# A change to a kernel

A Trainium2 kernel in raw Bass. Each change is traced through the code before it is run; then its result is given, and at the end why.

## The inputs

From the reference program:

~~~python
kernel_name = 'mk_audio_tower_d2_tok_audfeat1024_r4_c1dc9d'
~~~

The reference program's inputs, by name, type and shape:

~~~text
x: float32 [8, 512, 375]
L0_tok_W: float32 [64, 256]
L0_tok_b: float32 [256]
L0_tok_alpha: float32 [1]
L0_attn_W_in: float32 [3072, 256]
L0_attn_b_in: float32 [3072]
L0_attn_W_out: float32 [256, 1024]
L0_attn_b_out: float32 [256]
L0_ffn_gate_w: float32 [16, 256]
L0_ffn_gate_bias: float32 [16]
L0_ffn_w1: float32 [16, 128, 256]
L0_ffn_w2: float32 [16, 256, 128]
L0_ffn_w3: float32 [16, 128, 256]
L0_ffn_ws1: float32 [128, 256]
L0_ffn_ws2: float32 [256, 128]
L0_ffn_ws3: float32 [128, 256]
L1_attn_Wq: float32 [256, 256]
L1_attn_Wk: float32 [256, 256]
L1_attn_Wv: float32 [256, 256]
L1_attn_Wbeta: float32 [256, 16]
L1_attn_b_beta: float32 [16]
L1_attn_Wo: float32 [256, 256]
L1_attn_b_o: float32 [256]
L1_attn_ln_g: float32 [256]
L1_attn_ln_b: float32 [256]
L1_ffn_gate_W: float32 [8, 256]
L1_ffn_w1_e: float32 [8, 256, 1024]
L1_ffn_w3_e: float32 [8, 256, 1024]
L1_ffn_w2_e: float32 [8, 1024, 256]
L1_ffn_w1_s: float32 [8, 256, 128]
L1_ffn_w3_s: float32 [8, 256, 128]
L1_ffn_w2_s: float32 [8, 128, 256]
~~~

## The kernel

This version passes the check below. Parts that the changes do not touch are left out, as marked.

~~~python
import numpy as np
import concourse.bass as bass
from concourse import mybir
from contextlib import ExitStack
F32 = mybir.dt.float32
ALU = mybir.AluOpType
ACT = mybir.ActivationFunctionType
AX = mybir.AxisListType
B, L, N = 8, 512, 375
D, DK = 256, 64
P = 125
TB = N // P
TT = B * TB
LC = L // 128
DC = D // 128
NH, HD = 16, 64
HP = NH // 2
UW = 3 * 2 * HD
E0, F0 = 16, 128
E1, F1 = 8, 1024
FC1 = F1 // 128
H1, D1 = 16, 16
GT = 4
GN = GT * P
NG = TT // GT
EPS = 1e-5
SCALE = HD ** -0.5
MASKED = -1e30
BIG = 3e38
PRIMED = dict(x_free=2, tok_free=2, xt_ready=2, pj_read=2, rope_ready=2, masked=2, exped=2, ptT_ready=1,
              o_normed=1, oT_ready=2, hid0_ready=2, hid1_ready=2, y0_added=2, y1_added=2, stage_copied=2,
              u_made=2, vs_ready=1, beta_ready=1, scanned=2, scan_out=1, l1_added=3)
def wait_apart(eng, sem, value, unused):
    eng.wait_ge(sem, value)
    eng.sem_inc(unused, 1)
class Count:
    def __init__(self, eng, sem):
        self.eng, self.sem, self.base, self.n, self.outer = eng, sem, 0, 0, []
    def enter(self, it, per):
        self.outer.append((self.base, self.n))
        self.base, self.n = self.base + self.n + it * per, 0
    def leave(self, times, per):
        assert self.n == per, (self.n, per)
        base, n = self.outer.pop()
        self.base, self.n = base, n + times * per
    def __call__(self, ins, apart=None):
        ins.then_inc(self.sem, 1)
        self.n += 1
        if apart:
            wait_apart(self.eng, self.sem, self.base + self.n, apart)
        else:
            self.eng.wait_ge(self.sem, self.base + self.n)
def build(nc, x, dct, tok_w, tok_b, tok_alpha, w_in, b_in, w_out, b_out, sincos, mask, ident_in,
          gate0_w, gate0_b, ffn0_w, tri0, l1_w, l1_wk, l1_b_beta, l1_wo, l1_rows, gate1_w, ffn1_w, out):
    ctx = ExitStack()
    with ctx:
        def sb(name, shape):
            return ctx.enter_context(nc.sbuf_tensor(name, shape, F32))
        def sem(name):
            return ctx.enter_context(nc.semaphore(name))
        bank = [ctx.enter_context(nc.psum_tensor(f"bank{i}", [128, 512], F32)) for i in range(8)]
        Hs = sb("hidden", [P, TT, D])
        XN = sb("normed", [P, TT, D])
        XT = sb("normed_T", [128, DC, B * N])
        ident = sb("ident", [128, 128])
        stage = sb("norm_stage", [P, 2, D])
# ... lines 67 to 74 left out
        bout_rows = sb("bout_rows", [P, D])
        l1rows = sb("l1_rows", [P, 3, D])
        comb0 = sb("comb0", [P, TT, E0 + 1])
        gates1 = sb("gates1", [P, TT, E1 + 1])
        g0w = sb("gate0_w", [128, DC, E0])
        g1w = sb("gate1_w", [128, DC, E1])
        g0b = sb("gate0_b", [P, E0])
        tri = sb("tri", [P, E0, E0])
        small = sb("small", [P, 6, TT * E0])
        AR = 22600
        arena = sb("arena", [128, AR])
# ... lines 86 to 88 left out
            def take(self, parts, *dims):
                n = int(np.prod(dims))
                v = arena[0:parts, self.at:self.at + n]
                self.at += n
                assert self.at <= AR, self.at
                if len(dims) > 1:
                    names = "abcde"[:len(dims)]
                    v = v.rearrange(f"p ({' '.join(names)}) -> p {' '.join(names)}",
                                    **{k: d for k, d in zip(names[1:], dims[1:])})
                return v
# ... lines 99 to 123 left out
        on = xn_flat[:, HP * UW:HP * UW + TB * D * 4].rearrange("p (t a h d) -> p t a h d", t=TB, a=HP, h=2)
# ... lines 125 to 141 left out
        oo = a.take(128, 2, DC, N)
        ztmp = a.take(P, 2, D)
        a = Arena()
        fw = a.take(128, 2, 3 * DC * F1)
        fhid = a.take(128, 2, FC1, GN)
        fsg = a.take(128, 2, GN)
        oT1 = sb("heads_T", [128, HP, N])
        S = {}
        def s(name):
            if name not in S:
                S[name] = sem(name)
            return S[name]
        phase_done = s("phase_done")
        block = ctx.enter_context(nc.Block())
        def barrier(eng, k):
            eng.drain().then_inc(phase_done, 1)
            eng.wait_ge(phase_done, 5 * k)
        @block.sync
        def _(sp):
            for name, n in PRIMED.items():
                sp.sem_inc(s(name), n)
            sp.dma_start(cT, dct).then_inc(s("load_tok"), 16)
            sp.dma_start(tokw, tok_w).then_inc(s("load_tok"), 16)
            sp.dma_start(ident[:, :], ident_in).then_inc(s("load_tok"), 16)
            sp.dma_start(alpha[:, :], tok_alpha.partition_broadcast(P)).then_inc(s("load_tok"), 16)
            sp.dma_start(alpha_b[:, :], tok_b.partition_broadcast(P)).then_inc(s("load_tok"), 16)
            sp.dma_start(bout_rows[:, :], b_out.partition_broadcast(P)).then_inc(s("load_rows"), 16)
            sp.dma_start(l1rows[:, :, :], l1_rows.partition_broadcast(P)).then_inc(s("load_rows"), 16)
            sp.dma_start(g0b[:, :], gate0_b.partition_broadcast(P)).then_inc(s("load_rows"), 16)
            sp.dma_start(tri[:, :, :], tri0.partition_broadcast(P)).then_inc(s("load_rows"), 16)
            sp.dma_start(g0w[:, :, :], gate0_w).then_inc(s("load_rows"), 16)
            sp.dma_start(g1w[:, :, :], gate1_w).then_inc(s("load_rows"), 16)
            with sp.Fori(0, B // 2) as bb:
                for j in range(2):
                    sp.wait_ge(s("x_free"), 2 * bb + j + 1)
                    sp.dma_start(xbuf[:, j], x[bass.ds(2 * bb + j, 1)].rearrange("o (c p) n -> p (o c) n", p=128))\
                        .then_inc(s(f"x_ready{j}"), 16)
            barrier(sp, 1)
            sp.dma_start(win, w_in).then_inc(s("load_attn"), 16)
            sp.dma_start(bin_rows, b_in.partition_broadcast(P)).then_inc(s("load_attn"), 16)
            sp.dma_start(wout, w_out).then_inc(s("load_attn"), 16)
            sp.dma_start(cs, sincos).then_inc(s("load_attn"), 16)
            sp.dma_start(mk, mask).then_inc(s("load_attn"), 16)
            barrier(sp, 2)
            barrier(sp, 3)
            for i in range(2):
                sp.dma_start(w13[:, i], ffn0_w[i, :, 0:4 * F0]).then_inc(s(f"w0_ready{i}"), 16)
                sp.dma_start(w2[:, i], ffn0_w[i, :, 4 * F0:4 * F0 + D]).then_inc(s(f"w0_ready{i}"), 16)
            with sp.Fori(1, E0 // 2) as ee:
                for i in range(2):
                    sp.wait_ge(s("y0_ready"), (2 * ee + i - 1) * 2 * NG)
                    sp.dma_start(w13[:, i], ffn0_w[bass.ds(2 * ee + i, 1), :, 0:4 * F0].rearrange("o p n -> p (o n)"))\
                        .then_inc(s(f"w0_ready{i}"), 16)
                    sp.dma_start(w2[:, i], ffn0_w[bass.ds(2 * ee + i, 1), :, 4 * F0:4 * F0 + D].rearrange("o p n -> p (o n)"))\
                        .then_inc(s(f"w0_ready{i}"), 16)
            sp.wait_ge(s("y0_ready"), (E0 - 1) * 2 * NG)
            sp.dma_start(w13[:, 0], ffn0_w[E0, :, 0:4 * F0]).then_inc(s("w0_ready0"), 16)
            sp.dma_start(w2[:, 0], ffn0_w[E0, :, 4 * F0:4 * F0 + D]).then_inc(s("w0_ready0"), 16)
            barrier(sp, 4)
            sp.dma_start(lraw, l1_w).then_inc(s("load_l1"), 16)
            sp.dma_start(lwo, l1_wo).then_inc(s("load_l1"), 16)
            sp.dma_start(l1w[:, :, 0, :], l1_wk).then_inc(s("load_l1"), 16)
            sp.dma_start(bbeta, l1_b_beta).then_inc(s("load_l1"), 16)
            barrier(sp, 5)
            barrier(sp, 6)
            barrier(sp, 7)
            for i in range(2):
                sp.dma_start(fw[:, i], ffn1_w[i]).then_inc(s(f"w1_ready{i}"), 16)
            with sp.Fori(1, E1 // 2) as ee:
                for i in range(2):
                    sp.wait_ge(s("y1_ready"), (2 * ee + i - 1) * 2 * NG)
                    sp.dma_start(fw[:, i], ffn1_w[bass.ds(2 * ee + i, 1)].rearrange("o p n -> p (o n)"))\
                        .then_inc(s(f"w1_ready{i}"), 16)
            sp.wait_ge(s("y1_ready"), (E1 - 1) * 2 * NG)
            sp.dma_start(fw[:, 0], ffn1_w[E1]).then_inc(s("w1_ready0"), 16)
            barrier(sp, 8)
            sp.dma_start(out.rearrange("(t p) d -> p t d", p=P), Hs[:, :, :]).then_inc(s("stored"), 16)
            sp.wait_ge(s("stored"), 16)
        @block.tensor
        def _(pe):
            def transpose_normed(k):
                with pe.Fori(0, TT // 2) as tt:
                    for i in range(2):
                        g = k * TT + 2 * tt + i
                        pe.wait_ge(s("stage_ready"), g + 1)
                        pe.wait_ge(s("xt_ready"), g + 1)
                        for c in range(DC):
                            m = pe.transpose(bank[4 + i][:, c * P:(c + 1) * P], stage[:, i, c * 128:(c + 1) * 128],
                                             ident[0:P, 0:P])
                        m.then_inc(s("turned"), 1)
            def gate_scores(w, e, sem_name):
                for t in range(TT):
                    for c in range(DC):
                        m = pe.matmul(bank[0][0:P, t * e:(t + 1) * e], XT[:, c, t * P:(t + 1) * P], w[:, c, :],
                                      start=(c == 0), stop=(c == DC - 1))
                m.then_inc(s(sem_name), 1)
# ... lines 238 to 368 left out
                            m.then_inc(s(f"y{k}_ready"), 1)
            transpose_normed(1)
            pe.wait_ge(s("xt_ready"), 2 * TT + 2)
            pe.wait_ge(s("load_rows"), 96)
            gate_scores(g0w, E0, "gate0_made")
            def w0_1(i, c, f):
                return w13[:, i, 0, c, :]
# ... lines 376 to 382 left out
            with pe.Fori(0, E0 // 2) as ee:
                for i in range(2):
                    wait_apart(pe, s(f"w0_ready{i}"), 32 * ee + 32, s("unused"))
                    feed_forward(0, E0, 1, 2 * ee + i, i, w0_1, w0_3, w0_2, hid0)
            pe.wait_ge(s("w0_ready0"), 32 * (E0 // 2) + 32)
# ... lines 388 to 408 left out
            transpose_normed(3)
            pe.wait_ge(s("xt_ready"), 4 * TT + 2)
            gate_scores(g1w, E1, "gate1_made")
            barrier(pe, 7)
            fwv = fw.rearrange("p i (w n) -> p i w n", w=3)
            f13 = fwv[:, :, 0:2, :].rearrange("p i w (c n) -> p i w c n", c=DC)
            f2 = fwv[:, :, 2, :].rearrange("p i (f n) -> p i f n", f=FC1)
            def w1_1(i, c, f):
                return f13[:, i, 0, c, f * 128:(f + 1) * 128]
            def w1_3(i, c, f):
                return f13[:, i, 1, c, f * 128:(f + 1) * 128]
            def w1_2(i, f):
                return f2[:, i, f, :]
            def hid1(j, f):
                return fhid[:, j, f, :]
            with pe.Fori(0, E1 // 2) as ee:
                for i in range(2):
                    wait_apart(pe, s(f"w1_ready{i}"), 16 * ee + 16, s("unused"))
                    feed_forward(1, E1, FC1, 2 * ee + i, i, w1_1, w1_3, w1_2, hid1)
            pe.wait_ge(s("w1_ready0"), 16 * (E1 // 2) + 16)
            feed_forward(1, E1, FC1, E1, 0, w1_1, w1_3, w1_2, hid1)
            barrier(pe, 8)
        @block.scalar
        def _(act):
            def copy_turned(k):
                act.wait_ge(s("var_ready"), (k + 1) * (TT // 2))
                act.activation(sd[:, :], mv[:, :, 1], ACT.Sqrt, bias=eps[:, 0:1]).then_inc(s("sd_ready"), 1)
                with act.Fori(0, TT // 2) as tt:
                    for i in range(2):
                        act.wait_ge(s("turned"), k * TT + 2 * tt + i + 1)
                        act.activation(XT[:, :, bass.ds((2 * tt + i) * P, P)],
                                       bank[4 + i][:, 0:DC * P].rearrange("p (c n) -> p c n", c=DC),
                                       ACT.Copy).then_inc(s("xt_ready"), 1)
            act.wait_ge(s("eps_ready"), 1)
            barrier(act, 1)
# ... lines 444 to 474 left out
            def silus(k, fc, e, sgv):
                with act.Fori(0, NG // 2) as gg:
                    for j in range(2):
                        for f in range(fc):
                            n = (e * NG + 2 * gg + j) * fc + f
                            r = f % 2 if fc > 1 else j
                            act.wait_ge(s(f"up{k}_made"), n + 1)
                            act.wait_ge(s(f"hid{k}_ready"), n + 1)
                            act.activation(sgv[:, r, :], bank[r][:, 0:GN], ACT.Silu).then_inc(s(f"silu{k}"), 1)
# ... lines 484 to 493 left out
            with act.Fori(0, B) as b:
                for c in range(DC):
                    act.wait_ge(s("l1_made1"), DC * b + c + 1)
                    act.wait_ge(s("u_made"), DC * b + c + 1)
                    act.activation(vsb[:, c, :], bank[1][:, 0:N], ACT.Copy).then_inc(s("vs_ready"), 1)
                    act.wait_ge(s("l1_made2"), DC * b + c + 1)
                    act.wait_ge(s("scanned"), DC * b + c + 1)
# ... lines 501 to 507 left out
            act.wait_ge(s("gate1_max"), 1)
            act.activation(small[:, 1, 0:TT * E1], small[:, 0, 0:TT * E1], ACT.Exp).then_inc(s("gate1_exp"), 1)
            barrier(act, 7)
            with act.Fori(0, E1 // 2) as ee:
                for i in range(2):
                    silus(1, FC1, 2 * ee + i, fsg)
            silus(1, FC1, E1, fsg)
            barrier(act, 8)
        @block.gpsimd
        def _(pool):
            chain = Count(pool, s("pool_step"))
            pool.memset(eps[:, :], EPS).then_inc(s("eps_ready"), 1)
            barrier(pool, 1)
            barrier(pool, 2)
            pool.wait_ge(s("load_rows"), 96)
            pool.memset(qT[:, :, :, :], 0.0).then_inc(s("q_zero"), 1)
            pool.memset(vv[:, :, :, :, HD:HD + 1], 1.0).then_inc(s("q_zero"), 1)
            def rope(b, hp, par):
                for t in range(TB):
                    n = (b * HP + hp) * TB + t
                    r = (par + t) % 2
                    pool.wait_ge(s("roped"), n + 1)
                    pool.tensor_tensor(rk[:, par, t, :, 0:32], mcos[:, r, :, 1, :], msin[:, r, :, 0, :], ALU.add)
                    pool.tensor_tensor(rk[:, par, t, :, 32:64], mcos[:, r, :, 0, :], msin[:, r, :, 1, :],
                                       ALU.subtract).then_inc(s("rope_ready"), 1)
            with pool.Fori(0, B) as b:
                pool.wait_ge(s("pj_read"), b * HP * TB + 2)
                pool.tensor_copy(xtb, XT[:, :, bass.ds(b * N, N)]).then_inc(s("xtb_ready"), 1)
                for t in range(TB):
                    ins = pool.tensor_tensor(Hs[:, bass.ds(b * TB + t, 1), :].rearrange("p o d -> p (o d)"),
                                             Hs[:, bass.ds(b * TB + t, 1), :].rearrange("p o d -> p (o d)"),
                                             bout_rows[:, :], ALU.add)
                ins.then_inc(s("bout_added"), 1)
                rope(b, 0, 0)
                rope(b, 1, 1)
                with pool.Fori(0, HP // 2 - 1) as hh:
                    for i in range(2):
                        rope(b, 2 * hh + (2 + i), i)
            barrier(pool, 3)
            barrier(pool, 4)
            with pool.Fori(0, TT // 2) as tt:
                for i in range(2):
                    pool.wait_ge(s("stage_ready"), 2 * TT + 2 * tt + i + 1)
                    pool.tensor_copy(XN[:, bass.ds(2 * tt + i, 1), :].rearrange("p o d -> p (o d)"), stage[:, i, :])\
                        .then_inc(s("stage_copied"), 1)
            barrier(pool, 5)
            barrier(pool, 6)
            barrier(pool, 7)
            barrier(pool, 8)
        @block.vector
        def _(v):
            chain = Count(v, s("dve_step"))
            def tile(buf, g):
                return buf[:, bass.ds(g, 1), :].rearrange("p o d -> p (o d)")
            def variances(src, sem_name):
                with v.Fori(0, TT // 2) as tt:
                    chain.enter(tt, 3)
                    for i in range(2):
                        st = v.bn_stats(stats[:, i, :], tile(src, 2 * tt + i))
                        if i == 0:
                            st.then_inc(s("dve_step"), 1)
                            chain.n += 1
                    chain(st, apart=s("unused"))
                    for i in range(2):
                        ag = v.bn_aggr(pair[:, i, :], stats[:, i, :])
                    chain(ag)
                    v.tensor_copy(mv[:, bass.ds(2 * tt, 2), :], pair[:, :, :]).then_inc(s(sem_name), 1)
                chain.leave(TT // 2, 3)
            def normalise(k, src, extra_wait=None):
                variances(src, "var_ready")
                v.wait_ge(s("sd_ready"), k + 1)
                chain(v.reciprocal(rstd[:, :], sd[:, :]))
                with v.Fori(0, TT // 2) as tt:
                    for i in range(2):
                        g = 2 * tt + i
                        v.wait_ge(s("xt_ready"), k * TT + g + 1)
                        if extra_wait:
                            v.wait_ge(s(extra_wait), g + 1)
                        v.tensor_scalar(stage[:, i, :], tile(src, g), mv[:, bass.ds(g, 1), 0], rstd[:, bass.ds(g, 1)],
                                        ALU.subtract, ALU.mult).then_inc(s("stage_ready"), 1)
            v.wait_ge(s("load_tok"), 80)
            v.wait_ge(s("cw_made"), 1)
# ... lines 590 to 593 left out
            with v.Fori(0, B // 2) as bb:
                for i in range(2 * TB):
                    g = 2 * TB * bb + i
                    v.wait_ge(s("tok_made"), g + 1)
                    v.scalar_tensor_tensor(tile(Hs, g), bank[i % 2][0:P, 0:D], alpha[:, 0:1], alpha_b[:, :],
                                           ALU.mult, ALU.add).then_inc(s("tok_free"), 1)
            v.wait_ge(s("tok_free"), TT + 2)
            barrier(v, 1)
# ... lines 602 to 670 left out
            chain.leave(B, HP)
            barrier(v, 3)
            normalise(1, Hs)
            v.wait_ge(s("load_rows"), 96)
            def top(src, e, out_ap, keep_n, big_a, big_b, T):
                si = src.unsqueeze(3).to_broadcast([P, T, e, e])
                sj = src.unsqueeze(2).to_broadcast([P, T, e, e])
                tr = tri[:, 0:e, 0:e].unsqueeze(1).to_broadcast([P, T, e, e])
                chain(v.tensor_tensor(big_a, sj, si, ALU.is_equal))
                chain(v.tensor_tensor(big_a, big_a, tr, ALU.mult))
                chain(v.tensor_tensor(big_b, sj, si, ALU.is_gt))
                chain(v.tensor_tensor(big_a, big_a, big_b, ALU.add))
                chain(v.tensor_reduce(out_ap, big_a, AX.X, ALU.add))
                chain(v.tensor_scalar(out_ap, out_ap, float(keep_n), None, ALU.is_lt))
            def sm3(k, e):
                return small[:, k, 0:TT * e].rearrange("p (t e) -> p t e", e=e)
            v.wait_ge(s("gate0_sig"), 1)
# ... lines 688 to 704 left out
            chain(v.memset(comb0[:, :, E0:E0 + 1], 1.0))
            def experts(k, fc, e, sgv, hidden, gate):
                with v.Fori(0, NG // 2) as gg:
                    for j in range(2):
                        for f in range(fc):
                            n = (e * NG + 2 * gg + j) * fc + f
                            r = f % 2 if fc > 1 else j
                            v.wait_ge(s(f"silu{k}"), n + 1)
                            v.wait_ge(s(f"side{k}_made"), n + 1)
                            v.tensor_tensor(hidden(j, f), bank[2 + r][:, 0:GN], sgv[:, r, :], ALU.mult)\
                                .then_inc(s(f"hid{k}_ready"), 1)
                    for j in range(2):
                        m_ = e * NG + 2 * gg + j
                        for h in range(GT // 2):
                            v.wait_ge(s(f"y{k}_ready"), 2 * m_ + h + 1)
                            v.wait_ge(s(f"y{k}_added"), 2 * m_ + h + 1)
                            for t in range(2):
                                g = (2 * gg + j) * GT + 2 * h + t
                                ins = v.scalar_tensor_tensor(tile(Hs, g), bank[4 + h][0:P, t * D:(t + 1) * D],
                                                             gate(g), tile(Hs, g), ALU.mult, ALU.add)
                            ins.then_inc(s(f"y{k}_added"), 1)
# ... lines 726 to 777 left out
                    chain(v.tensor_tensor(tile(XN, g), tile(XN, g), l1rows[:, 2, :], ALU.add))
                    chain(v.tensor_tensor(tile(Hs, g), tile(Hs, g), tile(XN, g), ALU.add))
            chain.leave(TT // 2, 8)
            normalise(3, Hs)
            v.wait_ge(s("gate1_made"), 1)
            lg = bank[0][0:P, 0:TT * E1].rearrange("p (t e) -> p t e", e=E1)
            mx = small[:, 2, 0:TT]
            a0, a1 = sm3(0, E1), sm3(1, E1)
            chain(v.tensor_reduce(mx, lg, AX.X, ALU.max))
            v.tensor_tensor(a0, lg, mx.unsqueeze(2).to_broadcast([P, TT, E1]), ALU.subtract).then_inc(s("gate1_max"), 1)
            v.wait_ge(s("gate1_exp"), 1)
            sume = small[:, 3, 0:TT]
            chain(v.tensor_reduce(sume, a1, AX.X, ALU.add))
            chain(v.reciprocal(sume, sume))
            chain(v.tensor_tensor(a1, a1, sume.unsqueeze(2).to_broadcast([P, TT, E1]), ALU.mult))
            c8a = arena[0:P, 0:TT * 64].rearrange("p (t i j) -> p t i j", i=8, j=8)
            c8b = arena[0:P, TT * 64:2 * TT * 64].rearrange("p (t i j) -> p t i j", i=8, j=8)
            a4 = sm3(4, E1)
            top(a1, E1, a4, 2, c8a, c8b, TT)
            chain(v.tensor_tensor(a4, a4, a1, ALU.mult))
            chain(v.tensor_scalar(gates1[:, :, 0:E1], a4, 0.5, None, ALU.mult))
            chain(v.memset(gates1[:, :, E1:E1 + 1], 0.5 / E1))
            barrier(v, 7)
            def hid1(j, f):
                return fhid[:, j, f, :]
            with v.Fori(0, E1 // 2) as ee:
                for i in range(2):
                    experts(1, FC1, 2 * ee + i, fsg, hid1,
                            lambda g, e=2 * ee + i: gates1[:, bass.ds(g, 1), bass.ds(e, 1)].rearrange("p a b -> p (a b)"))
            experts(1, FC1, E1, fsg, hid1, lambda g: gates1[:, bass.ds(g, 1), E1])
            barrier(v, 8)
def kernel(x, L0_tok_W, L0_tok_b, L0_tok_alpha, L0_attn_W_in, L0_attn_b_in, L0_attn_W_out, L0_attn_b_out,
           L0_ffn_gate_w, L0_ffn_gate_bias, L0_ffn_w1, L0_ffn_w2, L0_ffn_w3, L0_ffn_ws1, L0_ffn_ws2, L0_ffn_ws3,
           L1_attn_Wq, L1_attn_Wk, L1_attn_Wv, L1_attn_Wbeta, L1_attn_b_beta, L1_attn_Wo, L1_attn_b_o,
           L1_attn_ln_g, L1_attn_ln_b, L1_ffn_gate_W, L1_ffn_w1_e, L1_ffn_w3_e, L1_ffn_w2_e,
           L1_ffn_w1_s, L1_ffn_w3_s, L1_ffn_w2_s):
    import concourse.bacc as bacc
    from concourse.bass_utils import run_bass_kernel_spmd
    def chunks(w):
        w = np.asarray(w)
        w = w.reshape(*w.shape[:-2], -1, 128, w.shape[-1])
        return np.swapaxes(w, -3, -2)
# ... lines 820 to 828 left out
    mask = np.zeros((P, 3 * P), np.float32)
    mask[:, 2 * P:] = np.where(np.arange(P)[None, :] > np.arange(P)[:, None], MASKED, 0.0)
    before = (np.arange(E0)[None, :] < np.arange(E0)[:, None]).astype(np.float32)
    heads = np.asarray(L0_attn_W_in).reshape(3, HP, 2 * HD, D).transpose(1, 0, 2, 3).reshape(HP * UW, D)
    head_bias = np.asarray(L0_attn_b_in).reshape(3, HP, 2 * HD).transpose(1, 0, 2).reshape(HP * UW)
    t = lambda w: np.swapaxes(np.asarray(w), -1, -2)
    ffn0 = np.concatenate([
        np.concatenate([flat(chunks(t(L0_ffn_w1)), 2), flat(chunks(t(L0_ffn_w3)), 2), t(L0_ffn_w2)], axis=2),
        np.concatenate([flat(chunks(t(L0_ffn_ws1)), 1), flat(chunks(t(L0_ffn_ws3)), 1), t(L0_ffn_ws2)], axis=1)[None]])
    side = lambda w: np.asarray(w).transpose(1, 0, 2).reshape(D, F1)
    ffn1 = np.concatenate([
        np.concatenate([flat(chunks(L1_ffn_w1_e), 2), flat(chunks(L1_ffn_w3_e), 2), flat(chunks(L1_ffn_w2_e), 2)], axis=2),
        np.concatenate([flat(chunks(side(L1_ffn_w1_s)), 1), flat(chunks(side(L1_ffn_w3_s)), 1),
                        flat(chunks(np.asarray(L1_ffn_w2_s).reshape(F1, D)), 1)], axis=1)[None]])
    arrays = {
# ... lines 844 to 849 left out
        "l1_b_beta": np.broadcast_to(np.asarray(L1_attn_b_beta)[:, None], (H1, D1)).reshape(DC, 128).T,
        "l1_wo": chunks(L1_attn_Wo),
        "l1_rows": np.stack([np.asarray(L1_attn_b_o), np.asarray(L1_attn_ln_g), np.asarray(L1_attn_ln_b)]),
        "gate1_w": chunks(t(L1_ffn_gate_W)), "ffn1_w": ffn1,
    }
    nc = bacc.Bacc("TRN2", target_bir_lowering=False, num_devices=1)
    arrays = {k + "_dram": np.ascontiguousarray(v) for k, v in arrays.items()}
    args = [nc.dram_tensor(k, v.shape, mybir.dt.from_np(v.dtype), kind="ExternalInput").ap() for k, v in arrays.items()]
    out = nc.dram_tensor("result_dram", [B * N, D], F32, kind="ExternalOutput").ap()
# ... lines 859 to 862 left out
~~~

## The check

Each version is built for the chip and then run in the instruction-level simulator with its race detector on. The run must end, and the outputs must be finite and agree with the reference within bounds. A version can fail by a data race, a semaphore race, a deadlock, NaN or inf, wrong values, a read of memory that it has not written, or a refusal by the build. The simulator fills memory that was never written with NaN and refuses most reads of bytes that still belong to an earlier tile.

## Change 1, to the kernel above

~~~diff
--- before.py
+++ after.py
@@ -23,12 +23,18 @@
 GT = 4
 GN = GT * P
 NG = TT // GT
+TOPK1 = 2
+SR = 256
+SLOTS = (TOPK1 * B * N + E1 * (SR - 1)) // SR
+RW = D + 1
+NOWHERE = 1 << 24
 EPS = 1e-5
 SCALE = HD ** -0.5
 MASKED = -1e30
 BIG = 3e38
 PRIMED = dict(x_free=2, tok_free=2, xt_ready=2, pj_read=2, rope_ready=2, masked=2, exped=2, ptT_ready=1,
-              o_normed=1, oT_ready=2, hid0_ready=2, hid1_ready=2, y0_added=2, y1_added=2, stage_copied=2,
+              o_normed=1, oT_ready=2, hid0_ready=2, hid1_ready=2, shid_ready=2, xsT_ready=2, ysb_ready=4, y_sent00=16, y_sent01=16,
+              y_sent10=16, y_sent11=16, y0_added=2, y1_added=2, stage_copied=2,
               u_made=2, vs_ready=1, beta_ready=1, scanned=2, scan_out=1, l1_added=3)
 def wait_apart(eng, sem, value, unused):
     eng.wait_ge(sem, value)
@@ -51,7 +57,8 @@
         else:
             self.eng.wait_ge(self.sem, self.base + self.n)
 def build(nc, x, dct, tok_w, tok_b, tok_alpha, w_in, b_in, w_out, b_out, sincos, mask, ident_in,
-          gate0_w, gate0_b, ffn0_w, tri0, l1_w, l1_wk, l1_b_beta, l1_wo, l1_rows, gate1_w, ffn1_w, out):
+          gate0_w, gate0_b, ffn0_w, tri0, l1_w, l1_wk, l1_b_beta, l1_wo, l1_rows, gate1_w, ffn1_w, earlier,
+          route_rows, dest_in, empty_row, out):
     ctx = ExitStack()
     with ctx:
         def sb(name, shape):
@@ -60,7 +67,7 @@
             return ctx.enter_context(nc.semaphore(name))
         bank = [ctx.enter_context(nc.psum_tensor(f"bank{i}", [128, 512], F32)) for i in range(8)]
         Hs = sb("hidden", [P, TT, D])
-        XN = sb("normed", [P, TT, D])
+        XN = sb("normed", [P, TT, RW])
         XT = sb("normed_T", [128, DC, B * N])
         ident = sb("ident", [128, 128])
         stage = sb("norm_stage", [P, 2, D])
@@ -75,7 +82,13 @@
         bout_rows = sb("bout_rows", [P, D])
         l1rows = sb("l1_rows", [P, 3, D])
         comb0 = sb("comb0", [P, TT, E0 + 1])
-        gates1 = sb("gates1", [P, TT, E1 + 1])
+        half_shared = sb("shared_weight", [P, 1])
+        gate_k = sb("gate_of_choice", [P, TOPK1, TT])
+        pos_k = ctx.enter_context(nc.sbuf_tensor("row_of_choice", [P, TOPK1, TT], mybir.dt.uint32))
+        slot_expert = ctx.enter_context(nc.sbuf_tensor("slot_expert", [1, SLOTS], mybir.dt.int32))
+        dest = ctx.enter_context(nc.sbuf_tensor("dest", [P, TOPK1, TT], mybir.dt.int32))
+        xs_dram = nc.dram_tensor("expert_rows", [SLOTS * SR, RW], F32, kind="Internal").ap()
+        ys_dram = nc.dram_tensor("expert_results", [TOPK1 * B * N, D], F32, kind="Internal").ap()
         g0w = sb("gate0_w", [128, DC, E0])
         g1w = sb("gate1_w", [128, DC, E1])
         g0b = sb("gate0_b", [P, E0])
@@ -142,9 +155,36 @@
         oo = a.take(128, 2, DC, N)
         ztmp = a.take(P, 2, D)
         a = Arena()
+        earl = a.take(P, P)
+        ones = a.take(P, P)
+        rows1 = a.take(P, TT * E1 + 12 + SLOTS + E1)
+        c8a = a.take(P, TT, E1, E1)
+        c8b = a.take(P, TT, E1, E1)
+        rank1 = a.take(P, TT, E1)
+        sel = a.take(P, 3, TT, E1)
+        tot = a.take(P, TT * E1)
+        incl = a.take(P, TT * E1)
+        nsl = a.take(P, E1)
+        send = a.take(P, E1)
+        sbase = a.take(P, E1)
+        ncmp = a.take(P, E1, 12)
+        scmp = a.take(1, SLOTS, E1)
+        sexp = a.take(1, SLOTS)
+        posf = a.take(P, TT)
+        prod = a.take(P, TT, E1)
+        a = Arena()
         fw = a.take(128, 2, 3 * DC * F1)
         fhid = a.take(128, 2, FC1, GN)
         fsg = a.take(128, 2, GN)
+        a = Arena()
+        a.take(128, 2, 3 * DC * F1)
+        shid = a.take(128, 2, FC1, SR)
+        ssg = a.take(128, 2, SR)
+        xs = a.take(128, 2, 2, RW)
+        xsT = a.take(128, 2, DC, SR)
+        ysb = a.take(128, 2, 2, D)
+        a = Arena()
+        back = a.take(P, TOPK1, TT, D)
         oT1 = sb("heads_T", [128, HP, N])
         S = {}
         def s(name):
@@ -156,6 +196,8 @@
         def barrier(eng, k):
             eng.drain().then_inc(phase_done, 1)
             eng.wait_ge(phase_done, 5 * k)
+        def tile_of(buf, g):
+            return buf[:, bass.ds(g, 1), 0:D].rearrange("p o d -> p (o d)")
         @block.sync
         def _(sp):
             for name, n in PRIMED.items():
@@ -171,6 +213,8 @@
             sp.dma_start(tri[:, :, :], tri0.partition_broadcast(P)).then_inc(s("load_rows"), 16)
             sp.dma_start(g0w[:, :, :], gate0_w).then_inc(s("load_rows"), 16)
             sp.dma_start(g1w[:, :, :], gate1_w).then_inc(s("load_rows"), 16)
+            sp.dma_start(dest[:, :, :], dest_in).then_inc(s("load_rows"), 16)
+            sp.dma_start(xs_dram, empty_row.partition_broadcast(SLOTS * SR)).then_inc(s("slots_empty"), 16)
             with sp.Fori(0, B // 2) as bb:
                 for j in range(2):
                     sp.wait_ge(s("x_free"), 2 * bb + j + 1)
@@ -204,19 +248,49 @@
             sp.dma_start(bbeta, l1_b_beta).then_inc(s("load_l1"), 16)
             barrier(sp, 5)
             barrier(sp, 6)
+            sp.dma_start(earl, earlier).then_inc(s("load_route"), 16)
+            sp.dma_start(rows1, route_rows.partition_broadcast(P)).then_inc(s("load_route"), 16)
             barrier(sp, 7)
+            sp.dma_start(fw[:, 1], ffn1_w[E1]).then_inc(s("w1_shared"), 16)
+            def slot_weights(slot, i):
+                e = sp.value_load(slot_expert[0:1, bass.ds(slot, 1)], min_val=0, max_val=E1 - 1)
+                sp.dma_start(fw[:, i], ffn1_w[bass.ds(e, 1)].rearrange("o p n -> p (o n)"))\
+                    .then_inc(s(f"w1_ready{i}"), 16)
+            def slot_rows(slot, i):
+                sp.dma_start(xs[:, i], xs_dram[bass.ds(slot * SR, SR), :].rearrange("(a p) n -> p a n", p=128))\
+                    .then_inc(s(f"xs_ready{i}"), 16)
+            slot_weights(0, 0)
+            sp.wait_ge(s("rows_sent"), 16 * TOPK1 * TT)
+            barrier(sp, 8)
+            slot_rows(0, 0)
+            slot_rows(1, 1)
+            slot_weights(1, 1)
+            with sp.Fori(0, (SLOTS - 3) // 2) as ss_:
+                for i in range(2):
+                    slot = 2 * ss_ + (2 + i)
+                    sp.wait_ge(s("slot_turned"), slot - 1)
+                    slot_rows(slot, i)
+                    sp.wait_ge(s("slot_out"), slot - 1)
+                    slot_weights(slot, i)
+            sp.wait_ge(s("slot_turned"), SLOTS - 2)
+            slot_rows(SLOTS - 1, 0)
+            sp.wait_ge(s("slot_out"), SLOTS - 2)
+            slot_weights(SLOTS - 1, 0)
             for i in range(2):
-                sp.dma_start(fw[:, i], ffn1_w[i]).then_inc(s(f"w1_ready{i}"), 16)
-            with sp.Fori(1, E1 // 2) as ee:
-                for i in range(2):
-                    sp.wait_ge(s("y1_ready"), (2 * ee + i - 1) * 2 * NG)
-                    sp.dma_start(fw[:, i], ffn1_w[bass.ds(2 * ee + i, 1)].rearrange("o p n -> p (o n)"))\
-                        .then_inc(s(f"w1_ready{i}"), 16)
-            sp.wait_ge(s("y1_ready"), (E1 - 1) * 2 * NG)
-            sp.dma_start(fw[:, 0], ffn1_w[E1]).then_inc(s("w1_ready0"), 16)
-            barrier(sp, 8)
-            sp.dma_start(out.rearrange("(t p) d -> p t d", p=P), Hs[:, :, :]).then_inc(s("stored"), 16)
-            sp.wait_ge(s("stored"), 16)
+                n = (SLOTS + 1 - i) // 2
+                for a_ in range(2):
+                    sp.wait_ge(s(f"y_sent{i}{a_}"), 16 * n + 16)
+            barrier(sp, 9)
+            yv = ys_dram.rearrange("(k t p) d -> p k t d", k=TOPK1, p=P)
+            for q in range(4):
+                for k in range(TOPK1):
+                    sp.dma_start(back[:, k, q * 6:(q + 1) * 6, :], yv[:, k, q * 6:(q + 1) * 6, :])\
+                        .then_inc(s(f"back{q}"), 16)
+            ov = out.rearrange("(t p) d -> p t d", p=P)
+            for q in range(4):
+                sp.wait_ge(s("summed"), q + 1)
+                sp.dma_start(ov[:, q * 6:(q + 1) * 6, :], Hs[:, q * 6:(q + 1) * 6, :]).then_inc(s("stored"), 16)
+            sp.wait_ge(s("stored"), 64)
         @block.tensor
         def _(pe):
             def transpose_normed(k):
@@ -369,7 +443,7 @@
                             m.then_inc(s(f"y{k}_ready"), 1)
             transpose_normed(1)
             pe.wait_ge(s("xt_ready"), 2 * TT + 2)
-            pe.wait_ge(s("load_rows"), 96)
+            pe.wait_ge(s("load_rows"), 112)
             gate_scores(g0w, E0, "gate0_made")
             def w0_1(i, c, f):
                 return w13[:, i, 0, c, :]
@@ -409,6 +483,11 @@
             transpose_normed(3)
             pe.wait_ge(s("xt_ready"), 4 * TT + 2)
             gate_scores(g1w, E1, "gate1_made")
+            pe.wait_ge(s("load_route"), 32)
+            pe.wait_ge(s("chosen"), 1)
+            pe.matmul(bank[1][0:P, 0:TT * E1], earl, sel[:, 2].rearrange("p t e -> p (t e)"), start=True, stop=True)
+            pe.matmul(bank[2][0:P, 0:TT * E1], ones, sel[:, 2].rearrange("p t e -> p (t e)"), start=True, stop=True)\
+                .then_inc(s("counted"), 1)
             barrier(pe, 7)
             fwv = fw.rearrange("p i (w n) -> p i w n", w=3)
             f13 = fwv[:, :, 0:2, :].rearrange("p i w (c n) -> p i w c n", c=DC)
@@ -421,13 +500,46 @@
                 return f2[:, i, f, :]
             def hid1(j, f):
                 return fhid[:, j, f, :]
-            with pe.Fori(0, E1 // 2) as ee:
-                for i in range(2):
-                    wait_apart(pe, s(f"w1_ready{i}"), 16 * ee + 16, s("unused"))
-                    feed_forward(1, E1, FC1, 2 * ee + i, i, w1_1, w1_3, w1_2, hid1)
-            pe.wait_ge(s("w1_ready0"), 16 * (E1 // 2) + 16)
-            feed_forward(1, E1, FC1, E1, 0, w1_1, w1_3, w1_2, hid1)
+            pe.wait_ge(s("w1_shared"), 16)
+            feed_forward(1, 0, FC1, 0, 1, w1_1, w1_3, w1_2, hid1)
             barrier(pe, 8)
+            def turn_rows(slot, i):
+                pe.wait_ge(s(f"xs_ready{i}"), slot * 8 + (16 - 8 * i))
+                pe.wait_ge(s("xsT_ready"), slot + 1)
+                for c in range(DC):
+                    for a_ in range(2):
+                        m = pe.transpose(bank[2 + i][:, (2 * c + a_) * 128:(2 * c + a_ + 1) * 128],
+                                         xs[:, i, a_, c * 128:(c + 1) * 128], ident[:, :])
+                m.then_inc(s("slot_turned"), 1)
+            def slot_hidden(slot, i):
+                pe.wait_ge(s(f"w1_ready{i}"), slot * 8 + (16 - 8 * i))
+                pe.wait_ge(s("xsT_ready"), slot + 3)
+                for f in range(FC1):
+                    pe.wait_ge(s("shid_ready"), slot * FC1 + f + 1)
+                    for q, w in enumerate((w1_1, w1_3)):
+                        for c in range(DC):
+                            m = pe.matmul(bank[f % 2][:, q * SR:(q + 1) * SR], w(i, c, f), xsT[:, i, c, :],
+                                          start=(c == 0), stop=(c == DC - 1))
+                    m.then_inc(s("slot_up"), 1)
+            def slot_result(slot, i):
+                pe.wait_ge(s("shid_ready"), (slot + 1) * FC1 + 2)
+                pe.wait_ge(s("ysb_ready"), 2 * slot + 1)
+                for a_ in range(2):
+                    for f in range(FC1):
+                        m = pe.matmul(bank[4 + 2 * i + a_][:, 0:D], shid[:, i, f, a_ * 128:(a_ + 1) * 128], w1_2(i, f),
+                                      start=(f == 0), stop=(f == FC1 - 1))
+                m.then_inc(s("slot_out"), 1)
+            turn_rows(0, 0)
+            with pe.Fori(0, (SLOTS - 1) // 2) as ss_:
+                slot_hidden(2 * ss_, 0)
+                turn_rows(2 * ss_ + 1, 1)
+                slot_hidden(2 * ss_ + 1, 1)
+                slot_result(2 * ss_, 0)
+                turn_rows(2 * ss_ + 2, 0)
+                slot_result(2 * ss_ + 1, 1)
+            slot_hidden(SLOTS - 1, 0)
+            slot_result(SLOTS - 1, 0)
+            barrier(pe, 9)
         @block.scalar
         def _(act):
             def copy_turned(k):
@@ -508,18 +620,39 @@
             act.wait_ge(s("gate1_max"), 1)
             act.activation(small[:, 1, 0:TT * E1], small[:, 0, 0:TT * E1], ACT.Exp).then_inc(s("gate1_exp"), 1)
             barrier(act, 7)
-            with act.Fori(0, E1 // 2) as ee:
-                for i in range(2):
-                    silus(1, FC1, 2 * ee + i, fsg)
-            silus(1, FC1, E1, fsg)
+            silus(1, FC1, 0, fsg)
             barrier(act, 8)
+            def copy_rows(slot, i):
+                act.wait_ge(s("slot_turned"), slot + 1)
+                act.activation(xsT[:, i].rearrange("p c n -> p (c n)"), bank[2 + i][:, :], ACT.Copy)\
+                    .then_inc(s("xsT_ready"), 1)
+            def slot_silu(slot, i):
+                for f in range(FC1):
+                    act.wait_ge(s("slot_up"), slot * FC1 + f + 1)
+                    act.activation(ssg[:, f % 2, :], bank[f % 2][:, 0:SR], ACT.Silu).then_inc(s("slot_silu"), 1)
+            def copy_results(slot, i):
+                act.wait_ge(s("slot_out"), slot + 1)
+                for a_ in range(2):
+                    act.wait_ge(s(f"y_sent{i}{a_}"), slot * 8 + (16 - 8 * i))
+                    act.activation(ysb[:, i, a_, :], bank[4 + 2 * i + a_][:, 0:D], ACT.Copy).then_inc(s("ysb_ready"), 1)
+            copy_rows(0, 0)
+            with act.Fori(0, (SLOTS - 1) // 2) as ss_:
+                slot_silu(2 * ss_, 0)
+                copy_rows(2 * ss_ + 1, 1)
+                slot_silu(2 * ss_ + 1, 1)
+                copy_results(2 * ss_, 0)
+                copy_rows(2 * ss_ + 2, 0)
+                copy_results(2 * ss_ + 1, 1)
+            slot_silu(SLOTS - 1, 0)
+            copy_results(SLOTS - 1, 0)
+            barrier(act, 9)
         @block.gpsimd
         def _(pool):
             chain = Count(pool, s("pool_step"))
             pool.memset(eps[:, :], EPS).then_inc(s("eps_ready"), 1)
             barrier(pool, 1)
             barrier(pool, 2)
-            pool.wait_ge(s("load_rows"), 96)
+            pool.wait_ge(s("load_rows"), 112)
             pool.memset(qT[:, :, :, :], 0.0).then_inc(s("q_zero"), 1)
             pool.memset(vv[:, :, :, :, HD:HD + 1], 1.0).then_inc(s("q_zero"), 1)
             def rope(b, hp, par):
@@ -548,17 +681,45 @@
             with pool.Fori(0, TT // 2) as tt:
                 for i in range(2):
                     pool.wait_ge(s("stage_ready"), 2 * TT + 2 * tt + i + 1)
-                    pool.tensor_copy(XN[:, bass.ds(2 * tt + i, 1), :].rearrange("p o d -> p (o d)"), stage[:, i, :])\
+                    pool.tensor_copy(tile_of(XN, 2 * tt + i), stage[:, i, :])\
                         .then_inc(s("stage_copied"), 1)
             barrier(pool, 5)
             barrier(pool, 6)
+            pool.memset(ones, 1.0).then_inc(s("ones_ready"), 1)
+            with pool.Fori(0, TT // 2) as tt:
+                for i in range(2):
+                    pool.wait_ge(s("stage_ready"), 3 * TT + 2 * tt + i + 1)
+                    pool.tensor_copy(tile_of(XN, 2 * tt + i), stage[:, i, :]).then_inc(s("stage_copied"), 1)
             barrier(pool, 7)
+            pool.wait_ge(s("slots_empty"), 16)
+            for k in range(TOPK1):
+                if k:
+                    pool.wait_ge(s("rows_sent"), 16 * k * TT)
+                pool.tensor_copy(XN[:, :, D].bitcast(mybir.dt.int32), dest[:, k, :]).then_inc(s("dest_ready"), 1)
+                pool.wait_ge(s("dest_ready"), k + 1)
+                for t in range(TT):
+                    pool.indirect_dma_start(out=xs_dram, out_offset=bass.IndirectOffsetOnAxis(ap=pos_k[:, k, t:t + 1], axis=0),
+                                            in_=XN[:, t, :], in_offset=None).then_inc(s("rows_sent"), 16)
             barrier(pool, 8)
+            def send_results(slot, i):
+                for a_ in range(2):
+                    pool.wait_ge(s("ysb_ready"), 2 * slot + a_ + 5)
+                    pool.sem_inc(s("unused"), 1)
+                    pool.indirect_dma_start(out=ys_dram,
+                                            out_offset=bass.IndirectOffsetOnAxis(
+                                                ap=xs[:, i, a_, D:RW].bitcast(mybir.dt.uint32), axis=0),
+                                            in_=ysb[:, i, a_, :], in_offset=None, bounds_check=TOPK1 * B * N - 1,
+                                            oob_is_err=False).then_inc(s(f"y_sent{i}{a_}"), 16)
+            with pool.Fori(0, (SLOTS - 1) // 2) as ss_:
+                send_results(2 * ss_, 0)
+                send_results(2 * ss_ + 1, 1)
+            send_results(SLOTS - 1, 0)
+            barrier(pool, 9)
         @block.vector
         def _(v):
             chain = Count(v, s("dve_step"))
             def tile(buf, g):
-                return buf[:, bass.ds(g, 1), :].rearrange("p o d -> p (o d)")
+                return tile_of(buf, g)
             def variances(src, sem_name):
                 with v.Fori(0, TT // 2) as tt:
                     chain.enter(tt, 3)
@@ -573,7 +734,7 @@
                     chain(ag)
                     v.tensor_copy(mv[:, bass.ds(2 * tt, 2), :], pair[:, :, :]).then_inc(s(sem_name), 1)
                 chain.leave(TT // 2, 3)
-            def normalise(k, src, extra_wait=None):
+            def normalise(k, src, extra_wait=None, extra_base=0):
                 variances(src, "var_ready")
                 v.wait_ge(s("sd_ready"), k + 1)
                 chain(v.reciprocal(rstd[:, :], sd[:, :]))
@@ -582,7 +743,7 @@
                         g = 2 * tt + i
                         v.wait_ge(s("xt_ready"), k * TT + g + 1)
                         if extra_wait:
-                            v.wait_ge(s(extra_wait), g + 1)
+                            v.wait_ge(s(extra_wait), extra_base + g + 1)
                         v.tensor_scalar(stage[:, i, :], tile(src, g), mv[:, bass.ds(g, 1), 0], rstd[:, bass.ds(g, 1)],
                                         ALU.subtract, ALU.mult).then_inc(s("stage_ready"), 1)
             v.wait_ge(s("load_tok"), 80)
@@ -671,7 +832,7 @@
             chain.leave(B, HP)
             barrier(v, 3)
             normalise(1, Hs)
-            v.wait_ge(s("load_rows"), 96)
+            v.wait_ge(s("load_rows"), 112)
             def top(src, e, out_ap, keep_n, big_a, big_b, T):
                 si = src.unsqueeze(3).to_broadcast([P, T, e, e])
                 sj = src.unsqueeze(2).to_broadcast([P, T, e, e])
@@ -681,7 +842,8 @@
                 chain(v.tensor_tensor(big_b, sj, si, ALU.is_gt))
                 chain(v.tensor_tensor(big_a, big_a, big_b, ALU.add))
                 chain(v.tensor_reduce(out_ap, big_a, AX.X, ALU.add))
-                chain(v.tensor_scalar(out_ap, out_ap, float(keep_n), None, ALU.is_lt))
+                if keep_n is not None:
+                    chain(v.tensor_scalar(out_ap, out_ap, float(keep_n), None, ALU.is_lt))
             def sm3(k, e):
                 return small[:, k, 0:TT * e].rearrange("p (t e) -> p t e", e=e)
             v.wait_ge(s("gate0_sig"), 1)
@@ -778,7 +940,7 @@
                     chain(v.tensor_tensor(tile(XN, g), tile(XN, g), l1rows[:, 2, :], ALU.add))
                     chain(v.tensor_tensor(tile(Hs, g), tile(Hs, g), tile(XN, g), ALU.add))
             chain.leave(TT // 2, 8)
-            normalise(3, Hs)
+            normalise(3, Hs, "stage_copied", TT)
             v.wait_ge(s("gate1_made"), 1)
             lg = bank[0][0:P, 0:TT * E1].rearrange("p (t e) -> p t e", e=E1)
             mx = small[:, 2, 0:TT]
@@ -790,22 +952,70 @@
             chain(v.tensor_reduce(sume, a1, AX.X, ALU.add))
             chain(v.reciprocal(sume, sume))
             chain(v.tensor_tensor(a1, a1, sume.unsqueeze(2).to_broadcast([P, TT, E1]), ALU.mult))
-            c8a = arena[0:P, 0:TT * 64].rearrange("p (t i j) -> p t i j", i=8, j=8)
-            c8b = arena[0:P, TT * 64:2 * TT * 64].rearrange("p (t i j) -> p t i j", i=8, j=8)
-            a4 = sm3(4, E1)
-            top(a1, E1, a4, 2, c8a, c8b, TT)
-            chain(v.tensor_tensor(a4, a4, a1, ALU.mult))
-            chain(v.tensor_scalar(gates1[:, :, 0:E1], a4, 0.5, None, ALU.mult))
-            chain(v.memset(gates1[:, :, E1:E1 + 1], 0.5 / E1))
+            top(a1, E1, rank1, None, c8a, c8b, TT)
+            v.wait_ge(s("load_route"), 32)
+            v.wait_ge(s("ones_ready"), 1)
+            for k in range(TOPK1):
+                v.tensor_scalar(sel[:, k], rank1, float(k), None, ALU.is_equal)
+            v.tensor_scalar(sel[:, 2], rank1, float(TOPK1), None, ALU.is_lt).then_inc(s("chosen"), 1)
+            v.wait_ge(s("chosen"), 1)
+            resets = rows1[:, 0:TT * E1]
+            full = rows1[:, TT * E1:TT * E1 + 12]
+            slotno = rows1[:, TT * E1 + 12:TT * E1 + 12 + SLOTS]
+            one8 = rows1[:, TT * E1 + 12 + SLOTS:]
+            for k in range(TOPK1):
+                chain(v.tensor_tensor(prod, sel[:, k], a1, ALU.mult))
+                chain(v.tensor_reduce(gate_k[:, k, :], prod, AX.X, ALU.add))
+            chain(v.tensor_scalar(gate_k[:, :, :], gate_k[:, :, :], 0.5, None, ALU.mult))
+            v.wait_ge(s("counted"), 1)
+            chain(v.tensor_copy(tot.rearrange("p (e t) -> p t e", e=E1),
+                                bank[2][0:P, 0:TT * E1].rearrange("p (t e) -> p t e", e=E1)))
+            chain(v.tensor_tensor_scan(incl, resets, tot, 0.0, ALU.mult, ALU.add))
+            cnt = incl.rearrange("p (e t) -> p e t", e=E1)[:, :, TT - 1]
+            chain(v.tensor_tensor(ncmp, cnt.unsqueeze(2).to_broadcast([P, E1, 12]),
+                                  full.unsqueeze(1).to_broadcast([P, E1, 12]), ALU.is_gt))
+            chain(v.tensor_reduce(nsl, ncmp, AX.X, ALU.add))
+            chain(v.tensor_tensor_scan(send, one8, nsl, 0.0, ALU.mult, ALU.add))
+            chain(v.tensor_tensor(sbase, send, nsl, ALU.subtract))
+            chain(v.tensor_scalar(sbase, sbase, float(SR), None, ALU.mult))
+            chain(v.tensor_tensor(scmp, send[0:1].unsqueeze(1).to_broadcast([1, SLOTS, E1]),
+                                  slotno[0:1].unsqueeze(2).to_broadcast([1, SLOTS, E1]), ALU.is_le))
+            chain(v.tensor_reduce(sexp, scmp, AX.X, ALU.add))
+            chain(v.tensor_scalar(sexp, sexp, float(E1 - 1), None, ALU.min))
+            chain(v.tensor_copy(slot_expert[:, :], sexp))
+            chain(v.tensor_tensor(incl, incl, tot, ALU.subtract))
+            i3 = incl.rearrange("p (e t) -> p e t", e=E1)
+            chain(v.tensor_tensor(i3, i3, sbase.unsqueeze(2).to_broadcast([P, E1, TT]), ALU.add))
+            chain(v.tensor_tensor(rank1, bank[1][0:P, 0:TT * E1].rearrange("p (t e) -> p t e", e=E1),
+                                  incl.rearrange("p (e t) -> p t e", e=E1), ALU.add))
+            for k in range(TOPK1):
+                chain(v.tensor_tensor(prod, sel[:, k], rank1, ALU.mult))
+                chain(v.tensor_reduce(posf, prod, AX.X, ALU.add))
+                chain(v.tensor_copy(pos_k[:, k, :], posf))
+            chain(v.memset(half_shared[:, :], 0.5 / E1))
             barrier(v, 7)
             def hid1(j, f):
                 return fhid[:, j, f, :]
-            with v.Fori(0, E1 // 2) as ee:
-                for i in range(2):
-                    experts(1, FC1, 2 * ee + i, fsg, hid1,
-                            lambda g, e=2 * ee + i: gates1[:, bass.ds(g, 1), bass.ds(e, 1)].rearrange("p a b -> p (a b)"))
-            experts(1, FC1, E1, fsg, hid1, lambda g: gates1[:, bass.ds(g, 1), E1])
+            experts(1, FC1, 0, fsg, hid1, lambda g: half_shared[:, 0:1])
             barrier(v, 8)
+            def slot_units(slot, i):
+                for f in range(FC1):
+                    v.wait_ge(s("slot_silu"), slot * FC1 + f + 1)
+                    v.tensor_tensor(shid[:, i, f, :], bank[f % 2][:, SR:2 * SR], ssg[:, f % 2, :], ALU.mult)\
+                        .then_inc(s("shid_ready"), 1)
+            with v.Fori(0, (SLOTS - 1) // 2) as ss_:
+                slot_units(2 * ss_, 0)
+                slot_units(2 * ss_ + 1, 1)
+            slot_units(SLOTS - 1, 0)
+            barrier(v, 9)
+            for q in range(4):
+                v.wait_ge(s(f"back{q}"), 32)
+                for k in range(TOPK1):
+                    for t in range(6 * q, 6 * q + 6):
+                        ins = v.scalar_tensor_tensor(Hs[:, t, :], back[:, k, t, :], gate_k[:, k, t:t + 1], Hs[:, t, :],
+                                                     ALU.mult, ALU.add)
+                    chain(ins)
+                v.sem_inc(s("summed"), 1)
 def kernel(x, L0_tok_W, L0_tok_b, L0_tok_alpha, L0_attn_W_in, L0_attn_b_in, L0_attn_W_out, L0_attn_b_out,
            L0_ffn_gate_w, L0_ffn_gate_bias, L0_ffn_w1, L0_ffn_w2, L0_ffn_w3, L0_ffn_ws1, L0_ffn_ws2, L0_ffn_ws3,
            L1_attn_Wq, L1_attn_Wk, L1_attn_Wv, L1_attn_Wbeta, L1_attn_b_beta, L1_attn_Wo, L1_attn_b_o,
@@ -829,6 +1039,11 @@
     mask = np.zeros((P, 3 * P), np.float32)
     mask[:, 2 * P:] = np.where(np.arange(P)[None, :] > np.arange(P)[:, None], MASKED, 0.0)
     before = (np.arange(E0)[None, :] < np.arange(E0)[:, None]).astype(np.float32)
+    earlier = (np.arange(P)[:, None] < np.arange(P)[None, :]).astype(np.float32)
+    route_rows = np.concatenate([np.tile(np.arange(TT) > 0, E1), np.arange(12) * SR, np.arange(SLOTS), np.ones(E1)])\
+        .astype(np.float32)
+    dest = np.arange(TOPK1 * B * N, dtype=np.int32).reshape(TOPK1, TT, P).transpose(2, 0, 1)
+    empty = np.concatenate([np.zeros(D, np.int32), np.array([NOWHERE], np.int32)]).view(np.float32)
     heads = np.asarray(L0_attn_W_in).reshape(3, HP, 2 * HD, D).transpose(1, 0, 2, 3).reshape(HP * UW, D)
     head_bias = np.asarray(L0_attn_b_in).reshape(3, HP, 2 * HD).transpose(1, 0, 2).reshape(HP * UW)
     t = lambda w: np.swapaxes(np.asarray(w), -1, -2)
@@ -850,7 +1065,8 @@
         "l1_b_beta": np.broadcast_to(np.asarray(L1_attn_b_beta)[:, None], (H1, D1)).reshape(DC, 128).T,
         "l1_wo": chunks(L1_attn_Wo),
         "l1_rows": np.stack([np.asarray(L1_attn_b_o), np.asarray(L1_attn_ln_g), np.asarray(L1_attn_ln_b)]),
-        "gate1_w": chunks(t(L1_ffn_gate_W)), "ffn1_w": ffn1,
+        "gate1_w": chunks(t(L1_ffn_gate_W)), "ffn1_w": ffn1, "earlier": earlier, "route_rows": route_rows,
+        "dest_in": dest, "empty_row": empty,
     }
     nc = bacc.Bacc("TRN2", target_bir_lowering=False, num_devices=1)
     arrays = {k + "_dram": np.ascontiguousarray(v) for k, v in arrays.items()}
~~~

### Trace

1. The diff, in order.
- Constants: TOPK1=2, SR=256, SLOTS=(6000+2040)//256=31, RW=257, NOWHERE=1<<24.
- PRIMED gains `shid_ready`, `xsT_ready`, `ysb_ready` and the four `y_sent`.
- XN rows widen to 257. `gates1` goes; `half_shared`, `gate_k`, `pos_k`, `slot_expert`, `dest` and two DRAM buffers come.
- New arena views: routing, slot, `back`.
- sync: `dest` and empty-row loads, route loads, slot weights and rows, quartered output.
- tensor: counting matmuls into banks 1 and 2, one shared expert, then `turn_rows`, `slot_hidden`, `slot_result` (banks 0-7).
- scalar: `copy_rows`, `slot_silu`, `copy_results`.
- gpsimd: `ones`, second XN copy, scatter of rows, `send_results`.
- vector: `extra_base`, routing arithmetic, `slot_units`, final sum.
- Host: new arrays.

2. Space. Slot views: fw ends at 12288, shid 16384, ssg 16896, xs 17924, xsT 18948, ysb 19972, below AR=22600. Routing views end at about 5332, inside fw[:, 0]. `back` takes 12288, exactly fw. The persistent tensors add 96 bytes for XN and a few hundred more against 864 removed. No space problem shows.

3. `tile_of` merges an o of size 1 with stride 257. The old `gates1[:, bass.ds(g, 1), bass.ds(e, 1)]` merge had the same non-contiguous size-1 form, so it builds. `xn_flat` needs 3072+3072=6144 elements and XN has 6168.

4. `load_rows` now has seven DMAs, 6*16+16=112, and the three printed waits say 112. Closed.

5. Second XN copy. `stage_copied` stands at 2+24 before normalise(3). g=0 waits 25, g=2 waits 27 and so needs the first new copy. Pool waits `stage_ready` 3*24+g+1, after vector's chained XN work. The stage double buffer holds.

6. Routing. `earl` is strictly k<m, so bank 1 counts earlier partitions; bank 2 gives totals. The scan resets at t=0 of each expert. `ncmp` compares counts up to 3000 with 0..11*256, giving ceil(cnt/256). The slot sum is at most 31. `sbase` plus the exclusive count plus the bank 1 value gives unique rows. `sexp` is capped at 7. PE waits `chosen`, which follows vector's `ones_ready` wait; `load_route` 32 covers both loads. Vector waits `counted` before reading the banks.

7. Scatter. Pool waits `slots_empty` 16 before the first row. For k=1 it waits `rows_sent` 384 before rewriting `XN[:, :, D]`. The dest copy is waited through `dest_ready`. sp waits 768 before barrier 8, so rows have landed before `slot_rows(0, 0)`. Offsets of different DMAs name different rows.

8. Shared expert. fw[:, 1] is loaded under `w1_shared`; `slot_weights(0, 0)` fills fw[:, 0], which routing left before barrier 7. `slot_weights(1, 1)` follows barrier 8. The inside of feed_forward is left out; its e=0 start agrees with the printed silus and experts.

9. Slot banks. With n=8*slot+f, `slot_hidden` waits `shid_ready` n+1 with 2 primed, so unit n-2 is finished before bank f%2 is rewritten. Vector reads the upper half only after `slot_silu`, hence after scalar's read of that bank. The second half's start clears bits, not data, as the Trainium skill's PSUM page states, so the finished first half survives.

10. Can PE overwrite bank 5 before scalar copies it? `slot_result` waits `ysb_ready` 2*slot+1; for slot 2 that is 5, though both copies of slot 0 make 6. The count alone is one short. However, `slot_hidden(2)` waits `xsT_ready` 5, which needs `copy_rows(2, 0)`, issued by scalar after `copy_results(0, 0)`. ScalarE is strict FIFO by the Trainium skill's TensorE page. For slot 3, `xsT_ready` 6 needs `copy_rows(3, 1)`, which follows `copy_results(1, 1)`. The short count is covered.

11. xsT[:, i] is rewritten by scalar after the silus of slot-2, hence after that slot's hidden matmuls. shid[:, i] of slot+2 needs `slot_up` of slot+2, which PE issues after `slot_result(slot)`. fw[:, i] reload for slot waits `slot_out` slot-1, so slot-2 is finished.

12. ysb. Scalar waits `y_sent{i}{a_}`: slots 0 and 1 wait 16 (primed), slot 2 waits 32 after the first send, slot 30 waits 256. Pool waits `ysb_ready` 2*slot+a_+5, with 4 primed: exact. The final sp waits are 272 and 256, with n=16 and 15. These hold.

13. Who else reads xs? `send_results` takes its scatter offsets from `xs[:, i, a_, D:RW]`, so xs[:, i] has two readers: PE's `turn_rows`, and Pool's sends late in the slot. The refill on sp is
`sp.wait_ge(s("slot_turned"), slot - 1)` then `slot_rows(slot, i)`.
Which wait covers the second reader?
- Slot 2, i=0: the wait is `slot_turned` 1, met when `turn_rows(0, 0)` completes. The DMA then writes all 257 columns of xs[:, 0], column 256 included.
- Pool's `send_results(0, 0)` starts at `ysb_ready` 5. That needs `copy_results(0, 0)`, which needs `slot_out` 1, issued by PE after 16 hidden chunks of slots 0 and 1. This is much later than `slot_turned` 1.
- sp has no `y_sent` wait before its loop ends, and `sp.wait_ge(s("slot_out"), slot - 1)` comes after `slot_rows`.

14. Can an earlier wait in the sp stream supply the order? For slot 2 none exists after barrier 8. For slot 16, sp passed `slot_out` 14 while handling slot 15, meaning the result of slot 13; the sends of slot 14 are still not implied. For the last, slot 30, `slot_turned` 29 and the earlier `slot_out` 28 do not cover slot 28's sends either. Every refill is unordered with the index read.

15. Effect on values. Slot 0's results would usually go out with slot 2's destinations. Slot 0's own destination rows in `ys_dram` could stay unwritten and be loaded into `back`. That would show only after barrier 9; the conflict itself is met at the first refill.

16. Tail. `back{q}` is waited at 32, `chain(ins)` precedes `summed`, and `stored` reaches 64. Barrier 9 exists on all five engines. No cycle appears.

17. Weighing. Banks, counts, routing and space close. The refill of xs against the Pool offset read has no ordering on any trip, so a data race on SBUF is forecast first, with wrong or unwritten result rows as its later consequence.

Verdict before the run: it fails with a data race (chance of passing: 4 in 100).

### Result

The version failed with a data race.

~~~text
RaceCondition: Single-core race (core 0)
READ(arena) without proper synchronization with prior op WRITE(arena) that updates xs_ready0 to 32, but this READ only waited on xs_ready0 >= 16. The prior op is SDMA packets on HWDGE queue of SP (qSPDynamicHW) engines 0,1,2,3,4,5,6,7,8,9,10,11,12,13,14,15 (#71 on engine 0).
Prior Instruction I-245 :  SP DMACopy out=[dt.float32@arena_set+16896:[[22600, 128], [257, 2], [1, 257]], R64[SP_bcreg0_lo:SP_bcreg0_hi]] in=[dt.float32@expert_rows_set:R[SP_tmp_243][[257, 128], [32896, 2], [1, 257]], R64[SP_bcreg0_lo:SP_bcreg0_hi]] queue=qSPDynamicHW mode=Copy oob_is_err=True cce_op=AluOpType.bypass single_packet=False ant_dge_precooked=True  update:S[xs_ready0]+=16
Current Instruction I-3248 :  PL DMACopy out=[dt.float32@expert_results_set:[[256, 6000], [1, 256]]] in=[dt.float32@arena_set+18948:[[22600, 128], [1, 256]], dt.uint32@arena_set+17152:[[22600, 128], [1, 1]], R[Pool_val_5999_3246]] queue=qPoolDynamic mode=Copy oob_is_err=False cce_op=AluOpType.bypass single_packet=False ant_dge_precooked=False  update:S[y_sent00]+=16
~~~

## Trying a fix

Step 13 found this. I-245, the `slot_rows` refill of `xs[:, 0]` that brings `xs_ready0` to 32, is unordered with I-3248, the `y_sent00` send whose index operand at 17152 is column 256, ordered only after `xs_ready0` 16. `slot_rows` must wait for both sends of slot - 2.

~~~diff
--- before.py
+++ after.py
@@ -258,4 +258,6 @@
                     .then_inc(s(f"w1_ready{i}"), 16)
             def slot_rows(slot, i):
+                for a_ in range(2):
+                    sp.wait_ge(s(f"y_sent{i}{a_}"), slot * 8 + (16 - 8 * i))
                 sp.dma_start(xs[:, i], xs_dram[bass.ds(slot * SR, SR), :].rearrange("(a p) n -> p a n", p=128))\
                     .then_inc(s(f"xs_ready{i}"), 16)
~~~

Slots 0 and 1 wait for the primed 16, slots 2 and 3 for 32, slot 30 for 256: always both sends of slot - 2. No cycle appears: `slot_result(slot - 2)` precedes `turn_rows(slot)` on PE, and the weights of slot - 1 are issued before this wait. The next send on each semaphore follows the refill, so no uncounted increment races. The remaining risk is a second fault in the slot phase or tail that this race hid. Chance of passing: 84 in 100.

The patched version stopped with an error in the simulator.

~~~text
RuntimeError: Attempt to update semaphore #116 y_sent00 in software dma but it must start at 0 and instead its value is 16
~~~

### A second try, on top of the first

The race on `xs` no longer appears, and the run now stops on another fault that it hid. The message refuses the software DMA's update of `y_sent00`, which must start at 0 but holds 16. `PRIMED` gives each of the four `y_sent` semaphores 16 through `sp.sem_inc`, and the first updates by DMA are the sends on the Pool queue. The Trainium skill's DMA page asks for a value of 0 at the first DMA use. The change set this off by priming them; `rows_sent`, also raised by Pool DMAs, is not primed. A repair has to drop all four primes and lower every wait on them by 16: scalar's in `copy_results`, sp's in `slot_rows`, and sp's final ones. The other primed semaphores at printed places are raised by engine instructions, so they may stay.

~~~diff
--- before.py
+++ after.py
@@ -34,6 +34,6 @@
 BIG = 3e38
 PRIMED = dict(x_free=2, tok_free=2, xt_ready=2, pj_read=2, rope_ready=2, masked=2, exped=2, ptT_ready=1,
-              o_normed=1, oT_ready=2, hid0_ready=2, hid1_ready=2, shid_ready=2, xsT_ready=2, ysb_ready=4, y_sent00=16, y_sent01=16,
-              y_sent10=16, y_sent11=16, y0_added=2, y1_added=2, stage_copied=2,
+              o_normed=1, oT_ready=2, hid0_ready=2, hid1_ready=2, shid_ready=2, xsT_ready=2, ysb_ready=4,
+              y0_added=2, y1_added=2, stage_copied=2,
               u_made=2, vs_ready=1, beta_ready=1, scanned=2, scan_out=1, l1_added=3)
 def wait_apart(eng, sem, value, unused):
@@ -259,5 +259,5 @@
             def slot_rows(slot, i):
                 for a_ in range(2):
-                    sp.wait_ge(s(f"y_sent{i}{a_}"), slot * 8 + (16 - 8 * i))
+                    sp.wait_ge(s(f"y_sent{i}{a_}"), slot * 8 - 8 * i)
                 sp.dma_start(xs[:, i], xs_dram[bass.ds(slot * SR, SR), :].rearrange("(a p) n -> p a n", p=128))\
                     .then_inc(s(f"xs_ready{i}"), 16)
@@ -282,5 +282,5 @@
                 n = (SLOTS + 1 - i) // 2
                 for a_ in range(2):
-                    sp.wait_ge(s(f"y_sent{i}{a_}"), 16 * n + 16)
+                    sp.wait_ge(s(f"y_sent{i}{a_}"), 16 * n)
             barrier(sp, 9)
             yv = ys_dram.rearrange("(k t p) d -> p k t d", k=TOPK1, p=P)
@@ -636,5 +636,5 @@
                 act.wait_ge(s("slot_out"), slot + 1)
                 for a_ in range(2):
-                    act.wait_ge(s(f"y_sent{i}{a_}"), slot * 8 + (16 - 8 * i))
+                    act.wait_ge(s(f"y_sent{i}{a_}"), slot * 8 - 8 * i)
                     act.activation(ysb[:, i, a_, :], bank[4 + 2 * i + a_][:, 0:D], ACT.Copy).then_inc(s("ysb_ready"), 1)
             copy_rows(0, 0)
~~~

Each semaphore starts at 0. Slots 0 and 1 wait for 0 and pass, slots 2 and 3 wait for 16, slot 30 for 240, and the final waits are 256 and 240 after 16 and 15 sends. Every wait still names the send of slot - 2, so the order is unchanged. A wait for 0 is new here, and the sends or the final sum may hide another fault; both seem less likely than a pass. Chance of passing: 80 in 100.

The patched version passed the check.

The pass confirms both patches together; it was not run on a chip. The patch cures both faults, giving up the overlap of the refill with the sends of slot - 2. The same waits could stand before the two later `slot_rows` calls. "Every wait still names the send of slot - 2" is too broad: those of slots 0 and 1 name none, and the final waits count all sends.

## Why change 1 failed

A buffer may be refilled only once each of its readers is ordered before the refill. For an indirect DMA, the offset column is read as part of the transfer, so its reader is the DMA and not only the engine that consumed the data. The rule comes from the code and the message. Before the change no `xs` existed: the printed refills by DMA were of `xbuf`, released by `x_free`, and of weight buffers, released by `y0_ready` and `y1_ready`.

The second rule is that a semaphore raised by a software DMA must be 0 at its first DMA use; the second run showed it. A buffer that is free at the start can then be expressed by lower waits instead of priming that semaphore.

A chip could be harmed by the race: the refill can land before the offset read, since the two DMAs are on different queues and no semaphore wait orders the one after the other. Slot 0's results could go to slot 2's rows and leave its own unwritten; not run.

The trace in hindsight. Step 13 decided the race by listing two readers of `xs`; step 14 rightly extended it to slots 16 and 30. Step 12 counted the `y_sent` waits correctly but accepted the priming, which the simulator refused once the race was gone; its totals 272 and 256 became 256 and 240 in the patched version. Step 8 rested partly on the left-out `feed_forward`. The first result confirms that the version builds, as step 3 expected. The later damage in step 15 was not run.

To carry over. When a column carried with the data serves as the offset of a late indirect DMA, check that the buffer's refill waits for that offset read as well as for the compute engine that consumes the data. Check too that a semaphore which a software DMA raises is 0 at its first DMA use.
